# Reordered TensorE schedule between the attention rounds and the expert loop, with the router-logits matmuls of the second chunk grouped and re-gated

A Trainium2 kernel in raw Bass, reviewed for correctness before it was run.

## The reference

~~~python
import numpy as np
import jax
import jax.numpy as jnp
def _softmax(x, axis=-1):
    return jax.nn.softmax(x, axis=axis)
def _gelu(x):
    return jax.nn.gelu(x, approximate=True)
def _silu(x):
    return jax.nn.silu(x)
def _sigmoid(x):
    return jax.nn.sigmoid(x)
def _layernorm(x, axis=-1, eps=1e-05):
    m = jnp.mean(x, axis=axis, keepdims=True)
    v = jnp.var(x, axis=axis, keepdims=True)
    return (x - m) / jnp.sqrt(v + eps)
def _scatter_add(tgt, idx, src, axis=0):
    return tgt.at[idx].add(src)
def _segment_sum(src, seg, n):
    return jax.ops.segment_sum(src, seg, n)
kernel_name = 'mk_xattn_seq_d1_seqx_r8_4beb77'
def setup_inputs(seed: int=0):
    np.random.seed(seed)
    _w = jnp.asarray
    def _rec_inputs():
        import jax
        import jax.numpy as jnp
        _rk = jax.random.key(seed)
        x = -0.0002928 + 1 * jax.random.normal(jax.random.fold_in(_rk, 1), (16, 64, 128), jnp.float32)
        _lenS = 64 - jax.random.randint(jax.random.fold_in(_rk, 7), (16,), 0, max(1, 64 // 4) + 1, jnp.int32)
        _lenS2 = 64 - jax.random.randint(jax.random.fold_in(_rk, 8), (16,), 0, max(1, 64 // 4) + 1, jnp.int32)
        _ctx_1024P = jax.random.normal(jax.random.fold_in(_rk, 11), (16, 16, 128), jnp.float32)
        _ctx_1024c = jax.random.dirichlet(jax.random.fold_in(_rk, 511), 0.3 * jnp.ones((16,), jnp.float32), (16, 64))
        _ctx_1024t = jnp.einsum('bsk,bkd->bsd', _ctx_1024c, _ctx_1024P)
        _ctx_1024t = _ctx_1024t * jax.lax.rsqrt(jnp.mean(jnp.square(_ctx_1024t)) + 1e-12) * 0.953939
        ctx_1024 = -1.39393e-06 + 0.999914 * (_ctx_1024t + 0.3 * jax.random.normal(jax.random.fold_in(_rk, 611), (16, 64, 128), jnp.float32))
        return (x, ctx_1024)
    x, ctx_1024 = _rec_inputs()
    def _L0_xattn_setup():
        import jax, jax.numpy as jnp
        import numpy as np
        B, S, SE, D, H, FF, E, K = (2, 256, 256, 128, 16, 512, 8, 2)
        HD = D // H
        def _layernorm(x, g, b):
            m = x.mean(-1, keepdims=True)
            v = ((x - m) ** 2).mean(-1, keepdims=True)
            return (x - m) / jnp.sqrt(v + 1e-05) * g + b
        def _attn(q_in, k_in, v_in, wq, bq, wk, bk, wv, bv, wo, bo, causal):
            Bq, Sq, Dm = q_in.shape
            Sk = k_in.shape[1]
            Q = (q_in @ wq + bq).reshape(Bq, Sq, H, HD)
            Kp = (k_in @ wk + bk).reshape(Bq, Sk, H, HD)
            V = (v_in @ wv + bv).reshape(Bq, Sk, H, HD)
            scores = jnp.einsum('bqhd,bkhd->bhqk', Q, Kp) / jnp.sqrt(jnp.float32(HD))
            if causal:
                mask = jnp.tril(jnp.ones((Sq, Sk), bool))
                scores = jnp.where(mask, scores, -jnp.inf)
            a = jax.nn.softmax(scores, axis=-1)
            o = jnp.einsum('bhqk,bkhd->bqhd', a, V).reshape(Bq, Sq, Dm)
            return o @ wo + bo
        def _moe(x, rw, rb, w1, b1, w2, b2):
            T = x.shape[0] * x.shape[1]
            xf = x.reshape(T, D)
            router_weights = jax.nn.softmax(xf @ rw + rb, axis=-1)
            topw, topi = jax.lax.top_k(router_weights, K)
            topw = jax.nn.softmax(topw, axis=-1)
            combine = jnp.zeros((T, E), xf.dtype).at[jnp.arange(T)[:, None], topi].add(topw)
            h = jax.nn.gelu(jnp.einsum('td,edf->etf', xf, w1) + b1[:, None, :], approximate=False)
            eo = jnp.einsum('etf,efd->etd', h, w2) + b2[:, None, :]
            out = jnp.einsum('etd,te->td', eo, combine)
            return out.reshape(x.shape)
        key = jax.random.key(seed)
        ks = jax.random.split(key, 32)
        w = lambda k, shape: jax.random.normal(k, shape, jnp.float32) * 0.02
        inp = {'x': jax.random.normal(ks[0], (B, S, D), jnp.float32), 'encoder_output': jax.random.normal(ks[1], (B, SE, D), jnp.float32), 'sa_wq': w(ks[2], (D, D)), 'sa_bq': jnp.zeros((D,), jnp.float32), 'sa_wk': w(ks[3], (D, D)), 'sa_bk': jnp.zeros((D,), jnp.float32), 'sa_wv': w(ks[4], (D, D)), 'sa_bv': jnp.zeros((D,), jnp.float32), 'sa_wo': w(ks[5], (D, D)), 'sa_bo': jnp.zeros((D,), jnp.float32), 'ca_wq': w(ks[6], (D, D)), 'ca_bq': jnp.zeros((D,), jnp.float32), 'ca_wk': w(ks[7], (D, D)), 'ca_bk': jnp.zeros((D,), jnp.float32), 'ca_wv': w(ks[8], (D, D)), 'ca_bv': jnp.zeros((D,), jnp.float32), 'ca_wo': w(ks[9], (D, D)), 'ca_bo': jnp.zeros((D,), jnp.float32), 'ln1_g': jnp.ones((D,), jnp.float32), 'ln1_b': jnp.zeros((D,), jnp.float32), 'ln2_g': jnp.ones((D,), jnp.float32), 'ln2_b': jnp.zeros((D,), jnp.float32), 'ln3_g': jnp.ones((D,), jnp.float32), 'ln3_b': jnp.zeros((D,), jnp.float32), 'router_w': w(ks[10], (D, E)), 'router_b': jnp.zeros((E,), jnp.float32), 'e_w1': w(ks[11], (E, D, FF)), 'e_b1': jnp.zeros((E, FF), jnp.float32), 'e_w2': w(ks[12], (E, FF, D)), 'e_b2': jnp.zeros((E, D), jnp.float32)}
        return inp
    _L0_xattn_all = _L0_xattn_setup()
    _L0_xattn_in = {k: v for k, v in _L0_xattn_all.items() if k in ('sa_wq', 'sa_bq', 'sa_wk', 'sa_bk', 'sa_wv', 'sa_bv', 'sa_wo', 'sa_bo', 'ca_wq', 'ca_bq', 'ca_wk', 'ca_bk', 'ca_wv', 'ca_bv', 'ca_wo', 'ca_bo', 'ln1_g', 'ln1_b', 'ln2_g', 'ln2_b', 'ln3_g', 'ln3_b', 'router_w', 'router_b', 'e_w1', 'e_b1', 'e_w2', 'e_b2')}
    del _L0_xattn_all
    return {'x': x, 'ctx_1024': ctx_1024, 'L0_xattn_sa_wq': _L0_xattn_in['sa_wq'], 'L0_xattn_sa_bq': _L0_xattn_in['sa_bq'], 'L0_xattn_sa_wk': _L0_xattn_in['sa_wk'], 'L0_xattn_sa_bk': _L0_xattn_in['sa_bk'], 'L0_xattn_sa_wv': _L0_xattn_in['sa_wv'], 'L0_xattn_sa_bv': _L0_xattn_in['sa_bv'], 'L0_xattn_sa_wo': _L0_xattn_in['sa_wo'], 'L0_xattn_sa_bo': _L0_xattn_in['sa_bo'], 'L0_xattn_ca_wq': _L0_xattn_in['ca_wq'], 'L0_xattn_ca_bq': _L0_xattn_in['ca_bq'], 'L0_xattn_ca_wk': _L0_xattn_in['ca_wk'], 'L0_xattn_ca_bk': _L0_xattn_in['ca_bk'], 'L0_xattn_ca_wv': _L0_xattn_in['ca_wv'], 'L0_xattn_ca_bv': _L0_xattn_in['ca_bv'], 'L0_xattn_ca_wo': _L0_xattn_in['ca_wo'], 'L0_xattn_ca_bo': _L0_xattn_in['ca_bo'], 'L0_xattn_ln1_g': _L0_xattn_in['ln1_g'], 'L0_xattn_ln1_b': _L0_xattn_in['ln1_b'], 'L0_xattn_ln2_g': _L0_xattn_in['ln2_g'], 'L0_xattn_ln2_b': _L0_xattn_in['ln2_b'], 'L0_xattn_ln3_g': _L0_xattn_in['ln3_g'], 'L0_xattn_ln3_b': _L0_xattn_in['ln3_b'], 'L0_xattn_router_w': _L0_xattn_in['router_w'], 'L0_xattn_router_b': _L0_xattn_in['router_b'], 'L0_xattn_e_w1': _L0_xattn_in['e_w1'], 'L0_xattn_e_b1': _L0_xattn_in['e_b1'], 'L0_xattn_e_w2': _L0_xattn_in['e_w2'], 'L0_xattn_e_b2': _L0_xattn_in['e_b2']}
def reference(x, ctx_1024, L0_xattn_sa_wq, L0_xattn_sa_bq, L0_xattn_sa_wk, L0_xattn_sa_bk, L0_xattn_sa_wv, L0_xattn_sa_bv, L0_xattn_sa_wo, L0_xattn_sa_bo, L0_xattn_ca_wq, L0_xattn_ca_bq, L0_xattn_ca_wk, L0_xattn_ca_bk, L0_xattn_ca_wv, L0_xattn_ca_bv, L0_xattn_ca_wo, L0_xattn_ca_bo, L0_xattn_ln1_g, L0_xattn_ln1_b, L0_xattn_ln2_g, L0_xattn_ln2_b, L0_xattn_ln3_g, L0_xattn_ln3_b, L0_xattn_router_w, L0_xattn_router_b, L0_xattn_e_w1, L0_xattn_e_b1, L0_xattn_e_w2, L0_xattn_e_b2):
    import jax
    import jax.numpy as jnp
    def _L0_xattn_ref(x, encoder_output, sa_wq, sa_bq, sa_wk, sa_bk, sa_wv, sa_bv, sa_wo, sa_bo, ca_wq, ca_bq, ca_wk, ca_bk, ca_wv, ca_bv, ca_wo, ca_bo, ln1_g, ln1_b, ln2_g, ln2_b, ln3_g, ln3_b, router_w, router_b, e_w1, e_b1, e_w2, e_b2):
        import jax, jax.numpy as jnp
        import numpy as np
        B, S, SE, D, H, FF, E, K = (2, 256, 256, 128, 16, 512, 8, 2)
        HD = D // H
        def _layernorm(x, g, b):
            m = x.mean(-1, keepdims=True)
            v = ((x - m) ** 2).mean(-1, keepdims=True)
            return (x - m) / jnp.sqrt(v + 1e-05) * g + b
        def _attn(q_in, k_in, v_in, wq, bq, wk, bk, wv, bv, wo, bo, causal):
            Bq, Sq, Dm = q_in.shape
            Sk = k_in.shape[1]
            Q = (q_in @ wq + bq).reshape(Bq, Sq, H, HD)
            Kp = (k_in @ wk + bk).reshape(Bq, Sk, H, HD)
            V = (v_in @ wv + bv).reshape(Bq, Sk, H, HD)
            scores = jnp.einsum('bqhd,bkhd->bhqk', Q, Kp) / jnp.sqrt(jnp.float32(HD))
            if causal:
                mask = jnp.tril(jnp.ones((Sq, Sk), bool))
                scores = jnp.where(mask, scores, -jnp.inf)
            a = jax.nn.softmax(scores, axis=-1)
            o = jnp.einsum('bhqk,bkhd->bqhd', a, V).reshape(Bq, Sq, Dm)
            return o @ wo + bo
        def _moe(x, rw, rb, w1, b1, w2, b2):
            T = x.shape[0] * x.shape[1]
            xf = x.reshape(T, D)
            router_weights = jax.nn.softmax(xf @ rw + rb, axis=-1)
            topw, topi = jax.lax.top_k(router_weights, K)
            topw = jax.nn.softmax(topw, axis=-1)
            combine = jnp.zeros((T, E), xf.dtype).at[jnp.arange(T)[:, None], topi].add(topw)
            h = jax.nn.gelu(jnp.einsum('td,edf->etf', xf, w1) + b1[:, None, :], approximate=False)
            eo = jnp.einsum('etf,efd->etd', h, w2) + b2[:, None, :]
            out = jnp.einsum('etd,te->td', eo, combine)
            return out.reshape(x.shape)
        x = _layernorm(x + _attn(x, x, x, sa_wq, sa_bq, sa_wk, sa_bk, sa_wv, sa_bv, sa_wo, sa_bo, True), ln1_g, ln1_b)
        x = _layernorm(x + _attn(x, encoder_output, encoder_output, ca_wq, ca_bq, ca_wk, ca_bk, ca_wv, ca_bv, ca_wo, ca_bo, False), ln2_g, ln2_b)
        x = _layernorm(x + _moe(x, router_w, router_b, e_w1, e_b1, e_w2, e_b2), ln3_g, ln3_b)
        return x
    x = _L0_xattn_ref(x, ctx_1024, L0_xattn_sa_wq, L0_xattn_sa_bq, L0_xattn_sa_wk, L0_xattn_sa_bk, L0_xattn_sa_wv, L0_xattn_sa_bv, L0_xattn_sa_wo, L0_xattn_sa_bo, L0_xattn_ca_wq, L0_xattn_ca_bq, L0_xattn_ca_wk, L0_xattn_ca_bk, L0_xattn_ca_wv, L0_xattn_ca_bv, L0_xattn_ca_wo, L0_xattn_ca_bo, L0_xattn_ln1_g, L0_xattn_ln1_b, L0_xattn_ln2_g, L0_xattn_ln2_b, L0_xattn_ln3_g, L0_xattn_ln3_b, L0_xattn_router_w, L0_xattn_router_b, L0_xattn_e_w1, L0_xattn_e_b1, L0_xattn_e_w2, L0_xattn_e_b2)
    return x
_drawn_inputs = setup_inputs
def setup_inputs(seed=0):
    import zlib
    import numpy as np
    out = dict(_drawn_inputs(seed))
    spreads = {'L0_xattn_sa_bq': (0.0, 0.8),
     'L0_xattn_sa_bk': (0.0, 2.0),
     'L0_xattn_sa_bv': (0.0, 0.1),
     'L0_xattn_sa_bo': (0.0, 0.1),
     'L0_xattn_ca_bq': (0.0, 2.0),
     'L0_xattn_ca_bk': (0.0, 2.0),
     'L0_xattn_ca_bv': (0.0, 0.311),
     'L0_xattn_ca_bo': (0.0, 0.1),
     'L0_xattn_ln1_g': (1.0, 0.2),
     'L0_xattn_ln1_b': (0.0, 0.1),
     'L0_xattn_ln2_g': (1.0, 0.2),
     'L0_xattn_ln2_b': (0.0, 0.1),
     'L0_xattn_ln3_g': (1.0, 0.2),
     'L0_xattn_ln3_b': (0.0, 0.1),
     'L0_xattn_router_b': (0.0, 0.1),
     'L0_xattn_e_b1': (0.0, 0.517),
     'L0_xattn_e_b2': (0.0, 0.1)}
    factors = {'L0_xattn_sa_wq': 8.0,
     'L0_xattn_sa_wk': 8.0,
     'L0_xattn_sa_wv': 3.289,
     'L0_xattn_ca_wq': 8.0,
     'L0_xattn_ca_wk': 8.0}
    for name, (base, spread) in spreads.items():
        noise = np.random.default_rng([zlib.crc32(name.encode()), seed]).standard_normal(out[name].shape)
        drawn = base * np.exp(spread * noise) if base else spread * noise
        out[name] = jnp.asarray(drawn.astype(out[name].dtype))
    for name, factor in factors.items():
        out[name] = (out[name] * factor).astype(out[name].dtype)
    return out
~~~

## The kernel before

This version failed with a data race:

~~~text
PsumBankConflict: PSUM bank conflict (core 0): Activation READ(act_ps) and the earlier PE WRITE(act_ps) both use PSUM bank 6, partitions 0-31, and nothing orders them: the earlier instruction is PE instruction #550 and engine Activation is only synchronized with PE instructions through #549. Two engines may not access one 2048-byte PSUM bank within the same 32-partition quadrant at the same time, reads included and whether or not their bytes overlap (here partitions 0-127 on PE and 0-127 on Activation): the bank is one single-ported RAM per partition and the hardware does not arbitrate. On trn2 the NEFF runs to completion and NRT reports TRAINIUM_NC_ERROR_TYPE_PSUM_COLLISION (NRT_EXEC_COMPLETED_WITH_ERR, code 1004), a colliding read can return corrupted data and a colliding Activation or DVE write is mostly dropped; measured for every pairing of a PE write, an Activation read or write and a DVE read or write in one block, clean across quadrants and across banks. Order the two with a semaphore wait, or put them on different banks. (neuron-cc's scheduler fences such pairs, in a pass concourse does not run; Tile serializes the accesses to each PSUM bank.)
Prior Instruction I-1888 :  PE Matmult wait:S[yT_ready]>=13 out=[dt.float32@act_ps_set+288:[[512, 128], [1, 8]]] in=[dt.float32@rw_sb_set:[[8, 128], [1, 8]], dt.float32@yT_set+1536:[[2048, 128], [1, 128]]] start_tensor_calc=True stop_tensor_calc=True tile_size=(128, 128) tile_position=(0, 0) 
[cut]
~~~

Parts that the change does not touch are left out, as marked.

~~~python
from contextlib import ExitStack
import concourse.bass as bass
from concourse import mybir
F32 = mybir.dt.float32
F32R = mybir.dt.float32r
BF16 = mybir.dt.bfloat16
ALU = mybir.AluOpType
ACT = mybir.ActivationFunctionType
AX = mybir.AxisListType
P = 128
D = 128
SEQ = 64
HEADS = 16
HD = D // HEADS
EPS = 1e-5
MASKED = -1e30
def build_decoder_layer(nc, x, ctx, sa, ca, ln, router_w, router_b, w1, b1, w2, b2, out):
    NSEQ = x.shape[0]
    TILES = NSEQ * SEQ // P
    UNITS = 2 * TILES
    E, _, FF = w1.shape
    FC = FF // P
    CH = 512
    CHUNKS = TILES * P // CH
    TPC = CH // P
    STEPS = CHUNKS * E
    SCALE = float(HD) ** -0.5
    HP = HEADS // 2
    SW = HEADS * SEQ
    SETW = 2 * TPC * SW
# ... lines 31 to 36 left out
    with ExitStack() as stack:
        def sb(name, shape, dt=F32):
            return stack.enter_context(nc.sbuf_tensor(name, shape, dt))
        def ps(name, shape):
            return stack.enter_context(nc.psum_tensor(name, shape, F32))
        def sem(name):
            return stack.enter_context(nc.semaphore(name))
# ... lines 44 to 47 left out
        LOGITS = 256
        x_sb = sb("x_sb", [P, TILES, D])
        keysT = sb("keysT", [P, 2, NSEQ, SEQ])
        VW = 4 * HD + 2
# ... lines 52 to 94 left out
        def early_sb(name, shape):
            return early.enter_context(nc.sbuf_tensor(name, shape, F32))
# ... lines 97 to 136 left out
        mv_ready, veps_ready, rstd_ready = sem("mv_ready"), sem("veps_ready"), sem("rstd_ready")
        xn_ready, xnT_ready, yT_ready = sem("xn_ready"), sem("xnT_ready"), sem("yT_ready")
        res0_ready, gx_ready, res_ready = sem("res0_ready"), sem("gx_ready"), sem("res_ready")
        w1_hi_ready, w1_lo_ready = sem("w1_hi_ready"), sem("w1_lo_ready")
        y2T_hi_ready, y2T_lo_ready = sem("y2T_hi_ready"), sem("y2T_lo_ready")
        logits_ready, logits_used, rchain, r_exp_in, r_exp = sem("logits_ready"), sem("logits_used"), sem("rchain"), sem("r_exp_in"), sem("r_exp")
        gate_parts_ready = sem("gate_parts_ready")
        gateT_ready, gate_rows_ready, gate_all_ready = sem("gateT_ready"), sem("gate_rows_ready"), sem("gate_all_ready")
# ... lines 145 to 155 left out
        OPENING = [n for n, o in enumerate(side) if o[4] is None]
        def side_bank(n):
            if side[n][4] is not None:
                return scores_ps[:, (side[n][4] + 1) % 2, 0, :]
            return scores_ps[:, n // 2, n % 2, :] if n < 4 else probsT_ps[:, n - 4, :]
        def read_count(n):
            who = side[n][3]
            return (pro_act if who == "act" else pro_dve), sum(o[3] == who for o in side[:n + 1])
        def product(what, a, part):
            return next(n for n, o in enumerate(side) if o[:3] == (what, a, part))
# ... lines 166 to 168 left out
        ACT_HEADS = 6
        PARTS = [(c * TPC, TPC) for c in range(CHUNKS - 1)] + [(TILES - TPC, TPC // 2), (TILES - TPC // 2, TPC // 2)]
        LATE = len(PARTS) - 1
        def summed_bank(p):
            return probsT_ps[:, (E - 1) % 2, :] if p < LATE - 1 else scores_ps[:, 0, p - LATE + 1, :]
        cast_bank = [dve_ps, act_ps]
        def up_bank(n):
# ... lines 176 to 179 left out
        def _(sp):
# ... lines 181 to 239 left out
            for e in range(E):
                if e < 2:
                    sp.wait_ge(w1_lo_ready, E - 1 + e)
                else:
                    sp.wait_ge(w2_lo_ready, e - 1)
                sp.dma_start(w1_raw[:, e % 2, :].rearrange("p (k d) -> p k d", d=D), w2_v[:, e, :, :]).then_inc(w2_in[e], 16)
# ... lines 246 to 250 left out
        def _(act):
            def side_read(n):
# ... lines 253 to 256 left out
                if what == "T":
                    nc.scalar.copy(srcT[:, a, part * 512:part * 512 + 512], side_bank(n)).then_inc(pro_act, 1)
                else:
                    act.wait_ge(col_in[f"bk{a}"], 16)
                    nc.scalar.activation(
# ... lines 262 to 287 left out
            def yT_copy(t):
                u = t - 4
                if u >= 0:
# ... lines 291 to 294 left out
                    nc.scalar.activation(yT[:, n, tile * P:(tile + 1) * P], act_ps[:, 0:P], ACT.Identity,
                                         bias=col[f"b{n}"][:], scale=col[f"g{n}"][:]).then_inc(yT_ready, 1)
            def weighed_copy(t):
                u = t - 2
# ... lines 299 to 344 left out
                probsT_copy(t)
                side_stage(t)
                exponentials(t)
                w1_leading(t)
            def router_exp(c, i):
                tiles = slice(c * TPC, (c + 1) * TPC)
                act.wait_ge(r_exp_in, 2 * c + i + 1)
                if i == 0:
                    nc.scalar.activation(r_buf[:, 2, tiles], r_buf[:, 1, tiles], ACT.Exp).then_inc(r_exp, 1)
                else:
                    nc.scalar.activation(r_one[:, 4, tiles], r_one[:, 3, tiles], ACT.Exp).then_inc(r_exp, 1)
            def leading(n):
                act.wait_ge(gelu_ready, n + 1)
                if n >= 2 * FC:
                    act.wait_ge(down_ready, n // FC - 1)
                nc.scalar.copy(h_hi[:, n % (2 * FC), :], h_raw[:, n % 4, :]).then_inc(h_hi_ready, 1)
            def gelu(n):
                act.wait_ge(up_ready, n + 1)
                if n >= 4:
                    act.wait_ge(h_lo_ready, n - 3)
                i = n % NB1
                nc.scalar.activation(h_raw[:, n % 4, :], up_bank(n), ACT.Gelu,
                                     bias=bias_cols[:, i:i + 1]).then_inc(gelu_ready, 1)
                if n >= 1:
                    leading(n - 1)
            def gate_copy(g):
                act.wait_ge(gate_cast, g + 1)
                if g >= 2:
                    act.wait_ge(term_ready, g - 1)
                nc.scalar.copy(gate_all[:, g % 2, :], cast_bank[g % 2][:, :]).then_inc(gate_all_ready, 1)
            def rows_copy(c):
                act.wait_ge(gateT_ready, c + 1)
                nc.scalar.copy(gate_rows[:, c * CH:(c + 1) * CH], cast_bank[0][0:2 * E, :]).then_inc(gate_rows_ready, 1)
            mixedT_copy(UNITS)
            router_exp(0, 0)
            weighed_copy(UNITS)
            probsT_copy(UNITS)
            yT_copy(UNITS)
            weighed_copy(UNITS + 1)
            mixedT_copy(UNITS + 1)
            router_exp(0, 1)
            gelu(0)
            gelu(1)
            yT_copy(UNITS + 1)
            gelu(2)
            gelu(3)
            mixedT_copy(UNITS + 2)
            gelu(4)
            yT_copy(UNITS + 2)
            rows_copy(0)
            gelu(5)
            gelu(6)
            gate_copy(0)
            gelu(7)
            yT_copy(UNITS + 3)
            for g in range(2, STEPS):
                for n in range(g * FC, (g + 1) * FC):
                    gelu(n)
                gate_copy(g - 1)
                if g + 2 < E:
                    w2_leading(g + 2)
                if g in (EXP1_STEP, EXP2_STEP):
                    router_exp(1, int(g == EXP2_STEP))
                if g == ROWS_STEP:
                    rows_copy(1)
            leading(STEPS * FC - 1)
            gate_copy(STEPS - 1)
        @block.tensor
        def _(pe):
            src_sb = [x_sb, ctx_sb]
            def side_product(n):
                what, a, part, who, rnd = side[n]
                bank = side_bank(n)
                if what == "T":
                    pe.wait_ge(src_in[a][part], 16)
                    for j in range(4):
                        mm = nc.tensor.transpose(bank[:, j * P:(j + 1) * P], src_sb[a][:, part * 4 + j, :], ident[:])
                elif what == "K":
                    s, v = read_count(product("T", a, part))
                    pe.wait_ge(s, v)
                    pe.wait_ge(w_in[a, "k"], 16)
                    mm = nc.tensor.matmul(bank, wqkvo[a, "k"][:], srcT[:, a, part * 512:part * 512 + 512],
                                          start=True, stop=True)
                else:
                    s, v = read_count(product("T", a, part // 2))
                    pe.wait_ge(s, v)
                    pe.wait_ge(w_in[a, "v"], 16)
                    for j in range(4):
                        b = part * 4 + j
                        for r in range(2):
                            mm = nc.tensor.matmul(bank[r * SEQ:(r + 1) * SEQ, j * D:(j + 1) * D],
                                                  srcT[:, a, b * SEQ:(b + 1) * SEQ], wqkvo[a, "v"][:],
                                                  start=True, stop=True)
                mm.then_inc(pro_ready, 1)
            def q_product(u):
                a, tile = u // TILES, u % TILES
                pe.wait_ge(w_in[a, "q"], 16)
                if a == 0:
                    rhs = srcT[:, 0, tile * P:(tile + 1) * P]
                    if tile % TPC == 0:
                        s, v = read_count(product("T", 0, tile // TPC))
                        pe.wait_ge(s, v)
                else:
                    pe.wait_ge(yT_ready, tile + 1)
                    rhs = yT[:, 0, tile * P:(tile + 1) * P]
                nc.tensor.matmul(act_ps[:, 0:P], wqkvo[a, "q"][:], rhs, start=True, stop=True).then_inc(q_ready, 1)
            pe.wait_ge(consts, 2)
            for n in OPENING[:3]:
                side_product(n)
            q_product(0)
            for n in OPENING[3:]:
                side_product(n)
            pe.wait_ge(consts, 4)
            def scores(t, half):
                if t >= UNITS:
                    return
                slot = t % 2
                a, s = t // TILES, t // TPC
                if half == 0:
                    pe.wait_ge(q_used, t + 1)
                    if s == 0:
                        pe.wait_ge(spread_act, ACT_HEADS)
                        pe.wait_ge(spread_dve, HEADS - ACT_HEADS)
                    else:
                        pe.wait_ge(keys_in[s], 16 * HEADS)
                    if t < 2:
                        for n in OPENING[2 * t:2 * t + 2]:
                            pe.wait_ge(*read_count(n))
                    else:
                        pe.wait_ge(shifted, t - 1)
                        if t >= 3:
                            pe.wait_ge(weighed_ready, t - 2)
                    if side_of(t - 1) is not None:
                        pe.wait_ge(*read_count(side_of(t - 1)))
                o = scores_ps[:, slot, half, :]
                if a == 0:
                    nc.tensor.matmul(o, ident_bf[:], mask_bf[:], start=True, stop=False, skip_group_check=True)
                for b in range(2):
                    mm = nc.tensor.matmul(
                        o[b * SEQ:(b + 1) * SEQ, :], qT[:, slot, b * SEQ:(b + 1) * SEQ],
                        keys_bd[:, s % 2, 2 * (t % TPC) + b, half * HP:(half + 1) * HP, :],
                        start=(a == 1), stop=True, skip_group_check=True)
                if half == 1:
                    mm.then_inc(scores_ready, 1)
            def mixed_transpose(t):
                u, w = t - 4, t - 3
                if 0 <= w < UNITS:
                    pe.wait_ge(mixed_ready, w + 1)
                    if u - 1 >= 0:
                        pe.wait_ge(yT_ready, u)
                    nc.tensor.transpose(act_ps[:, 0:P], mixed[:, w % 2, :], ident[:]).then_inc(mixedT_ready, 1)
            def project(t):
                w = t - 3
                if 0 <= w < UNITS:
                    pe.wait_ge(mixedT_used, w + 1)
                    pe.wait_ge(w_in[w // TILES, "o"], 16)
                    nc.tensor.matmul(dve_ps[:, 0:D], mixedT[:, w % 2, :], wqkvo[w // TILES, "o"][:],
                                     start=True, stop=True).then_inc(proj_ready, 1)
            def xn_transpose(t):
                u = t - 4
                if u >= 0:
                    pe.wait_ge(xn_ready, u + 1)
                    nc.tensor.transpose(act_ps[:, 0:P], xn[:, u % 2, :], ident[:]).then_inc(xnT_ready, 1)
            def side_stage(t):
                if side_of(t) is not None:
                    if t >= 1:
                        pe.wait_ge(shifted, t)
                    else:
                        for n in OPENING[2:4]:
                            pe.wait_ge(*read_count(n))
                    side_product(side_of(t))
            def weigh(t):
                v, other = t - 2, (t + 1) % 2
                if 0 <= v < UNITS:
                    a, tile = v // TILES, v % TILES
                    pe.wait_ge(probsT_copied, 2 * v + 2)
                    pe.wait_ge(pro_dve, read_count(product("V", a, tile // 2))[1])
                    pe.wait_ge(shifted, min(t, UNITS))
                    for hp in range(HP):
                        r = (hp % 2) * SEQ
                        mm = nc.tensor.matmul(
                            scores_ps[r:r + VW, other, 1, (hp // 2) * P:(hp // 2 + 1) * P],
                            vals[:, a, tile, hp, :], probsT[:, v % 2, hp * P:(hp + 1) * P], start=True, stop=True)
                    mm.then_inc(pv_ready, 1)
            def queries(t):
                u, w = t - 4, t - 3
                if t + 1 < UNITS:
                    if u >= 0:
                        pe.wait_ge(yT_ready, u + 1)
                    elif w >= 0:
                        pe.wait_ge(mixedT_used, w + 1)
                    if t == B1_ROUND:
                        pe.wait_ge(bias_in, 16 * 2)
                        nc.tensor.transpose(act_ps[:, 128:128 + NB1 + E], bias_rows[:],
                                            ident[0:NB1 + E, 0:NB1 + E]).then_inc(biasT_ready, 1)
                    q_product(t + 1)
            def probs_transpose(t):
                p = t - 1
                if 0 <= p < UNITS:
                    pe.wait_ge(probs_ready, p + 1)
                    for half in range(2):
                        if p >= 1:
                            pe.wait_ge(probsT_copied, 2 * p - 1 + half)
                        else:
                            pe.wait_ge(*read_count(OPENING[4 + half]))
                        for j in range(4):
                            hp = half * 4 + j
                            mm = nc.tensor.transpose(probsT_ps[:, half, j * P:(j + 1) * P],
                                                     probs[:, p % 2, hp * P:(hp + 1) * P], ident[:])
                        mm.then_inc(probsT_ready, 1)
            def logits(t):
                u = t - 4
                if u >= TILES:
                    tile = u % TILES
                    if u == TILES:
                        pe.wait_ge(small_in, 16 * 4)
                        pe.wait_ge(bias_done, 1)
                    pe.wait_ge(yT_ready, u + 1)
                    if t + 1 < UNITS:
                        pe.wait_ge(q_used, t + 2)
                    mm = nc.tensor.matmul(act_ps[:, LOGITS + tile * E:LOGITS + (tile + 1) * E],
                                          yT[:, 1, tile * P:(tile + 1) * P], rw_sb[:], start=True, stop=True)
                    if tile % TPC == TPC - 1:
                        mm.then_inc(logits_ready, 1)
            def weighed_transpose(t):
                v, w = t - 2, t - 3
                if 0 <= v < UNITS:
                    pe.wait_ge(weighed_ready, v + 1)
                    if w >= 0:
                        pe.wait_ge(summed_ready, w + 1)
                    for r in range(4):
                        mm = nc.tensor.transpose(dve_ps[:, r * P:(r + 1) * P], weighed[:, v % 2, r * P:(r + 1) * P], ident[:])
                    mm.then_inc(weighedT_ready, 1)
            for t in range(UNITS):
                scores(t, 0)
                mixed_transpose(t)
                scores(t, 1)
                project(t)
                xn_transpose(t)
                side_stage(t)
                weigh(t)
                queries(t)
                probs_transpose(t)
                weighed_transpose(t)
                logits(t)
            def up(n):
                c, e, k = n // FC // E, n // FC % E, n % FC
                pe.wait_ge(w1_lo_ready, e + 1)
                pe.wait_ge(y2T_lo_ready, (c + 1) * TPC)
                if n < 2:
                    pe.wait_ge(shifted, UNITS - 1 + n)
                elif n < 4:
                    pe.wait_ge(weighed_ready, UNITS + 2 - n)
                else:
                    pe.wait_ge(gelu_ready, n - FC + 1)
                f = slice(k * P, (k + 1) * P)
                tok = slice(c * CH, (c + 1) * CH)
                nc.tensor.matmul(up_bank(n), w1_hi[:, e, f], y2T_hi[:, tok], start=True, stop=False)
                nc.tensor.matmul(up_bank(n), w1_hi[:, e, f], y2T_lo[:, tok], start=False, stop=False)
                nc.tensor.matmul(up_bank(n), w1_lo[:, e, f], y2T_hi[:, tok], start=False, stop=True).then_inc(up_ready, 1)
            def down(g):
                e = g % E
                pe.wait_ge(w2_lo_ready, e + 1)
                if g >= 2:
                    pe.wait_ge(term_ready, g - 1)
                if g == E + 1:
                    pe.wait_ge(accT_used, 1)
                halves = 2 if g == STEPS - 1 else 1
                for half in range(halves):
                    t = slice(half * CH // 2, (half + 1) * CH // 2) if halves == 2 else slice(0, CH)
                    if half == 1:
                        pe.wait_ge(term_ready, g)
                    for k in range(FC):
                        n = g * FC + k
                        pe.wait_ge(h_lo_ready, n + 1)
                        for i, (w, h) in enumerate(((w2_hi, h_hi), (w2_lo, h_hi), (w2_hi, h_lo))):
                            mm = nc.tensor.matmul(probsT_ps[:, (g + half) % 2, t], w[:, e, k, :], h[:, n % (2 * FC), t],
                                                  start=(k == 0 and i == 0), stop=(k == FC - 1 and i == 2))
                    mm.then_inc(down_ready, 1)
            def cast_gate(g):
                c, e = g // E, g % E
                if g == 0:
                    pe.wait_ge(select_ready, 1)
                if g == 1:
                    pe.wait_ge(yT_ready, UNITS)
                    pe.wait_ge(logits_used, CHUNKS)
                if g >= 2:
                    pe.wait_ge(gate_all_ready, g - 1)
                pe.wait_ge(gate_rows_ready, 1 if g < ROWS_STEP else CHUNKS)
                nc.tensor.matmul(cast_bank[g % 2][:, :], select[:, e, :], gate_rows[:, c * CH:(c + 1) * CH],
                                 start=True, stop=True).then_inc(gate_cast, 1)
            def transpose_sum(p):
                i, n = PARTS[p]
                pe.wait_ge(acc_ready, {LATE: STEPS + 1, LATE - 1: STEPS}.get(p, (p + 1) * E))
                for j in range(n):
                    mm = nc.tensor.transpose(summed_bank(p)[:, j * P:(j + 1) * P],
                                             acc[:, (i + j) * P:(i + j + 1) * P], ident[:])
                mm.then_inc(accT_ready, 1)
            def gate_transpose(c):
                pe.wait_ge(gate_parts_ready, 2 * (c + 1))
                if c == 0:
                    pe.wait_ge(summed_ready, UNITS)
                else:
                    pe.wait_ge(gate_all_ready, ROWS_STEP - 1)
                for j in range(TPC):
                    mm = nc.tensor.transpose(cast_bank[0][0:2 * E, j * P:(j + 1) * P],
                                             gate_parts[:, c * TPC + j].bitcast(F32).rearrange("p n e -> p (n e)"), ident[:])
                mm.then_inc(gateT_ready, 1)
            pe.wait_ge(logits_used, 1)
            mixed_transpose(UNITS)
            weigh(UNITS)
            project(UNITS)
            probs_transpose(UNITS)
            xn_transpose(UNITS)
            weighed_transpose(UNITS)
            up(0)
            weigh(UNITS + 1)
            up(1)
            mixed_transpose(UNITS + 1)
            logits(UNITS)
            project(UNITS + 1)
            up(2)
            xn_transpose(UNITS + 1)
            weighed_transpose(UNITS + 1)
            logits(UNITS + 1)
            up(3)
            mixed_transpose(UNITS + 2)
            up(4)
            project(UNITS + 2)
            xn_transpose(UNITS + 2)
            logits(UNITS + 2)
            gate_transpose(0)
            up(5)
            up(6)
            cast_gate(0)
            up(7)
            down(0)
            xn_transpose(UNITS + 3)
            logits(UNITS + 3)
            for g in range(2, STEPS + 1):
                if g < STEPS:
                    for n in range(g * FC, (g + 1) * FC):
                        up(n)
                cast_gate(g - 1)
                down(g - 1)
                if g == ROWS_STEP:
                    gate_transpose(1)
                if g == E + 1:
                    transpose_sum(0)
            transpose_sum(1)
            transpose_sum(2)
        @block.vector
        def _(dve):
            def side_read(n):
                what, a, part, who, _ = side[n]
                if who != "dve":
                    return
                dve.wait_ge(pro_ready, n + 1)
                if what == "T":
                    nc.vector.tensor_copy(srcT[:, a, part * 512:part * 512 + 512], side_bank(n)).then_inc(pro_dve, 1)
                    return
                dve.wait_ge(bv_in[a], 16)
                dve.wait_ge(vals_zeroed[a], 3)
                for par in range(2):
                    r = slice(par * SEQ, (par + 1) * SEQ)
                    for b in range(2):
                        src = side_bank(n)[r, :].rearrange("p (t b h r d) -> p t b h r d", t=2, b=2, h=HP, r=2)[:, :, b, :, par, :]
                        bias = bc[f"bv{a}"][r, :].rearrange("p (h r d) -> p h r d", h=HP, r=2)[:, :, par, :]
                        bias = bias.unsqueeze(1).broadcast_to((SEQ, 2, HP, HD))
                        c = (b * 2 + par) * HD
                        ins = nc.vector.tensor_tensor(vals[r, a, part * 2:part * 2 + 2, :, c:c + HD], src, bias, ALU.add)
                ins.then_inc(pro_dve, 1)
            def zero_vals(a):
                nc.vector.memset(vals[:, a].rearrange("p t h v -> p (t h v)"), 0.0).then_inc(vals_zeroed[a], 1)
                dve.wait_ge(vals_zeroed[a], 1)
                for par in range(2):
                    nc.vector.memset(vals[par * SEQ:(par + 1) * SEQ, a, :, :, 4 * HD + par], 1.0).then_inc(vals_zeroed[a], 1)
            zero_vals(0)
            side_read(0)
            dve.wait_ge(pro_act, 2)
            dve.wait_ge(consts, 1)
            for h in range(ACT_HEADS, HEADS):
                nc.vector.tensor_scalar(keys_bd[:, 0, :, h, :], keysT[:, 0, 0:8, :], own_head[:, h:h + 1], None,
                                        ALU.mult).then_inc(spread_dve, 1)
            side_read(4)
            side_read(5)
            def residual(t):
                w = t - 3
                if 0 <= w < UNITS:
                    n, tile = w // TILES, w % TILES
                    dve.wait_ge(proj_ready, w + 1)
                    if w == 0:
                        dve.wait_ge(res0_ready, 1)
                    if n == 1:
                        dve.wait_ge(res_ready, tile + 1)
                    nc.vector.tensor_tensor(summed[:, w % 2, :], dve_ps[:, 0:D], res[:, n, tile, :],
                                            ALU.add).then_inc(summed_ready, 1)
                    dve.wait_ge(summed_ready, w + 1)
                    nc.vector.bn_stats(stats[:, w % 2, :], summed[:, w % 2, :]).then_inc(stats_ready, 1)
                    dve.wait_ge(stats_ready, w + 1)
                    nc.vector.bn_aggr(mv[:, w % 2, :], stats[:, w % 2, :]).then_inc(mv_ready, 1)
                    dve.wait_ge(mv_ready, w + 1)
                    nc.vector.tensor_scalar(veps[:, w % 2:w % 2 + 1], mv[:, w % 2, 1:2], EPS, None,
                                            ALU.add).then_inc(veps_ready, 1)
            def maximum(t):
                if t < UNITS:
                    dve.wait_ge(scores_ready, t + 1)
                    nc.vector.tensor_reduce(top[:, t % 2, :],
                                            scores_ps[:, t % 2].rearrange("p a (h k) -> p (a h) k", k=SEQ),
                                            AX.X, ALU.max).then_inc(max_ready, 1)
            def side_stage(t):
                if side_of(t) is not None:
                    side_read(side_of(t))
            def shift(t):
                if t < UNITS:
                    dve.wait_ge(max_ready, t + 1)
                    if t >= 2:
                        dve.wait_ge(probsT_ready, 2 * (t - 1))
                    nc.vector.tensor_tensor(
                        probs[:, t % 2, :].rearrange("p (h k) -> p h k", k=SEQ),
                        scores_ps[:, t % 2].rearrange("p a (h k) -> p (a h) k", k=SEQ),
                        top[:, t % 2, :].unsqueeze(2).broadcast_to((P, HEADS, SEQ)), ALU.subtract).then_inc(shifted, 1)
            def normalise(t):
                w = t - 3
                if 0 <= w < UNITS:
                    dve.wait_ge(rstd_ready, w + 1)
                    if w >= 2:
                        dve.wait_ge(xnT_ready, w - 1)
                        dve.wait_ge(gx_ready, min(w - 1, TILES))
                    nc.vector.tensor_scalar(xn[:, w % 2, :], summed[:, w % 2, :], mv[:, w % 2, 0:1],
                                            rstd[:, w % 2:w % 2 + 1], ALU.subtract, ALU.mult).then_inc(xn_ready, 1)
            def mix(t):
                u = t - 2
                if 0 <= u < UNITS:
                    dve.wait_ge(weighedT_ready, u + 1)
                    wt = dve_ps[:].rearrange("p (h x) -> p h x", x=SEQ)
                    nc.vector.reciprocal(rsum[:, u % 2, :].rearrange("p (h r) -> p h r", r=2),
                                         wt[:, :, 4 * HD:4 * HD + 2]).then_inc(rsum_ready, 1)
                    dve.wait_ge(rsum_ready, u + 1)
                    if u >= 2:
                        dve.wait_ge(mixedT_ready, u - 1)
                    for b in range(2):
                        q = slice(b * SEQ, (b + 1) * SEQ)
                        ins = nc.vector.tensor_tensor(
                            mixed[q, u % 2, :].rearrange("p (h r d) -> p h r d", h=HP, r=2),
                            wt[q, :, b * 2 * HD:(b + 1) * 2 * HD].rearrange("p h (r d) -> p h r d", r=2),
                            rsum[q, u % 2, :].rearrange("p (h r) -> p h r", r=2).unsqueeze(3).broadcast_to((SEQ, HP, 2, HD)),
                            ALU.mult)
                    ins.then_inc(mixed_ready, 1)
            for t in range(UNITS):
                maximum(t)
                residual(t)
                side_stage(t)
                shift(t)
                mix(t)
                if t == 1:
                    zero_vals(1)
                normalise(t)
            count = [0]
            def link(ins):
                count[0] += 1
                ins.then_inc(rchain, 1)
                dve.wait_ge(rchain, count[0])
            def over_experts(v):
                return v.unsqueeze(2).broadcast_to((P, TPC, E))
            def router_views(c):
                t = slice(c * TPC, (c + 1) * TPC)
                return [r_buf[:, i, t] for i in range(9)] + [r_one[:, i, t] for i in range(8)]
            ranks = rank[:].unsqueeze(1).broadcast_to((P, TPC, E))
            def router_logits(c):
                lg, sh, ex, pr, key, pick1, left, pick2, tmp, lmax, lsum, m1, dif, e21, den, gate1, gate2 = router_views(c)
                dve.wait_ge(logits_ready, c + 1)
                dve.wait_ge(small_in, 16 * 4)
                first = LOGITS + c * TPC * E
                nc.vector.tensor_tensor(lg, act_ps[:, first:first + TPC * E].rearrange("p (t e) -> p t e", e=E),
                                        rb_bc[:].unsqueeze(1).broadcast_to((P, TPC, E)), ALU.add).then_inc(logits_used, 1)
                dve.wait_ge(logits_used, c + 1)
                link(nc.vector.tensor_reduce(lmax, lg, AX.X, ALU.max))
                nc.vector.tensor_tensor(sh, lg, over_experts(lmax), ALU.subtract).then_inc(r_exp_in, 1)
            def router_picks(c):
                lg, sh, ex, pr, key, pick1, left, pick2, tmp, lmax, lsum, m1, dif, e21, den, gate1, gate2 = router_views(c)
                dve.wait_ge(r_exp, 2 * c + 1)
                link(nc.vector.tensor_reduce(lsum, ex, AX.X, ALU.add))
                link(nc.vector.reciprocal(den, lsum))
                link(nc.vector.tensor_tensor(pr, ex, over_experts(den), ALU.mult))
                link(nc.vector.tensor_reduce(m1, pr, AX.X, ALU.max))
                def pick(src, most, chosen):
                    link(nc.vector.tensor_tensor(key, src, over_experts(most), ALU.is_equal))
                    link(nc.vector.tensor_tensor(key, key, ranks, ALU.mult))
# ... lines 834 to 861 left out
            def add_expert(g):
                c, e = g // E, g % E
                dve.wait_ge(gate_all_ready, g + 1)
                halves = 2 if g == STEPS - 1 else 1
                if e > 0:
                    dve.wait_ge(acc_ready, g)
                for half in range(halves):
# ... lines 869 to 875 left out
                    dve.wait_ge(term_ready, g + half + 1)
                    nc.vector.tensor_tensor(acc[:, tok], term[:, g % 2, t], (yT[:, 1] if e == 0 else acc)[:, tok],
                                            ALU.add).then_inc(acc_ready, 1)
            l3 = [0]
# ... lines 880 to 951 left out
        def _(pool):
# ... lines 953 to 1007 left out
            for u in range(UNITS):
# ... lines 1009 to 1012 left out
                if n == 0:
# ... lines 1014 to 1018 left out
                    nc.gpsimd.tensor_tensor(w1_lo[:, tile, :], w1_raw[:, tile % 2, :], w1_hi[:, tile, :].bitcast(F32),
                                            ALU.subtract).then_inc(w1_lo_ready, 1)
                else:
                    pool.wait_ge(yT_ready, u + 1)
                    c = slice(tile * P, (tile + 1) * P)
                    nc.gpsimd.tensor_copy(y2T_hi[:, c], yT[:, 1, c]).then_inc(y2T_hi_ready, 1)
# ... lines 1025 to 1050 left out
_NAMES = ["x", "ctx_1024"] + [
# ... lines 1052 to 1054 left out
def kernel(**inputs):
# ... lines 1056 to 1060 left out
    for name in _NAMES:
        a = np.ascontiguousarray(inputs[name])
        arrays[f"in_{name}"] = a
        ap[name.replace("L0_xattn_", "")] = nc.dram_tensor(
            f"in_{name}", a.shape, mybir.dt.from_np(a.dtype), kind="ExternalInput").ap()
    shape = inputs["x"].shape
    out = nc.dram_tensor("out_0", shape, F32, kind="ExternalOutput").ap()
# ... lines 1068 to 1074 left out
~~~

## The change

The change removes the collision on the shared `act_ps` bank by issuing the last four router-logits matmuls together, after the final normalised tile has been transposed and copied out. The wait that protects the first chunk's logits moves into the first tail transpose that overwrites their bank. That lets `weigh(UNITS)` and `up(0)` start earlier. The remaining first-expert products are spread between the transposes and projections, so that TensorE has work while the other engines drain the last attention units.

~~~diff
--- before.py
+++ after.py
@@ -491,8 +491,10 @@
                 if 0 <= w < UNITS:
                     pe.wait_ge(mixed_ready, w + 1)
                     if u - 1 >= 0:
                         pe.wait_ge(yT_ready, u)
+                    if t == UNITS:
+                        pe.wait_ge(logits_used, 1)
                     nc.tensor.transpose(act_ps[:, 0:P], mixed[:, w % 2, :], ident[:]).then_inc(mixedT_ready, 1)
             def project(t):
                 w = t - 3
                 if 0 <= w < UNITS:
@@ -558,9 +560,9 @@
                     tile = u % TILES
                     if u == TILES:
                         pe.wait_ge(small_in, 16 * 4)
                         pe.wait_ge(bias_done, 1)
-                    pe.wait_ge(yT_ready, u + 1)
+                    pe.wait_ge(yT_ready, u + 1 if t < UNITS else UNITS)
                     if t + 1 < UNITS:
                         pe.wait_ge(q_used, t + 2)
                     mm = nc.tensor.matmul(act_ps[:, LOGITS + tile * E:LOGITS + (tile + 1) * E],
                                           yT[:, 1, tile * P:(tile + 1) * P], rw_sb[:], start=True, stop=True)
@@ -649,38 +651,37 @@
                 for j in range(TPC):
                     mm = nc.tensor.transpose(cast_bank[0][0:2 * E, j * P:(j + 1) * P],
                                              gate_parts[:, c * TPC + j].bitcast(F32).rearrange("p n e -> p (n e)"), ident[:])
                 mm.then_inc(gateT_ready, 1)
-            pe.wait_ge(logits_used, 1)
+            weigh(UNITS)
+            up(0)
             mixed_transpose(UNITS)
-            weigh(UNITS)
+            probs_transpose(UNITS)
             project(UNITS)
-            probs_transpose(UNITS)
             xn_transpose(UNITS)
             weighed_transpose(UNITS)
-            up(0)
             weigh(UNITS + 1)
             up(1)
             mixed_transpose(UNITS + 1)
-            logits(UNITS)
+            up(2)
             project(UNITS + 1)
-            up(2)
+            up(3)
             xn_transpose(UNITS + 1)
             weighed_transpose(UNITS + 1)
-            logits(UNITS + 1)
-            up(3)
+            up(4)
             mixed_transpose(UNITS + 2)
-            up(4)
+            up(5)
             project(UNITS + 2)
             xn_transpose(UNITS + 2)
-            logits(UNITS + 2)
             gate_transpose(0)
-            up(5)
             up(6)
             cast_gate(0)
             up(7)
             down(0)
             xn_transpose(UNITS + 3)
+            logits(UNITS)
+            logits(UNITS + 1)
+            logits(UNITS + 2)
             logits(UNITS + 3)
             for g in range(2, STEPS + 1):
                 if g < STEPS:
                     for n in range(g * FC, (g + 1) * FC):
~~~

## The check

The check is the build for the chip, then a run in the instruction-level simulator with its race detector on. The run must end, and the outputs must be finite and agree with the reference within bounds. The ways it can end:

A. it passes
B. a data race: two accesses to the same memory (SBUF, PSUM or DRAM) that nothing orders, a PSUM bank conflict among them
C. a semaphore race: a wait that different increments can meet, or an increment or clear that is not ordered with a wait and can change what the wait sees
D. deadlock or hang: instructions wait on each other for ever, whether the build finds the cycle, the simulator stops, or the run times out
E. NaN or inf turns up in an output or on the way
F. wrong values: finite, but they differ from the reference by more than the check allows
G. a read of memory that was never written or still holds another tile's data, or an access out of bounds
H. the build refuses the kernel: no space, an operand or instruction that the hardware rules do not allow, or a check of the builder such as low-precision accumulation
I. the chip stops the program with an error

## The review, before the run

Sizes: TILES=8, UNITS=16, E=8, FC=4, TPC=4, CHUNKS=2, STEPS=16. Only TensorE's order and two waits change. The ScalarE, VectorE and GpSimd streams are as before.

**`act_ps` (one bank), the bank that failed.** The PSUM page of the Trainium skill says that accesses by two engines to one bank and quadrant collide whatever columns they touch, so every pair must be ordered.
- `mixed_transpose(16)` overwrites the bank after `yT_ready`>=12 and the new `logits_used`>=1. Both `yT_copy(15)` and VectorE's read of the first logits are finished.
- `xn_transpose(16)`, `(17)` and `(18)` each follow a `project` that waits for `mixedT_used` 14, 15 and 16.
- `mixed_transpose(17)` and `(18)` wait for `yT_ready` 13 and 14.
- `xn_transpose(19)` waits only for `xn_ready`, and the removed `logits(18)` used to wait for `yT_ready` 15 just before it. The cover is now indirect. `cast_gate(0)` waits for `gate_rows_ready`>=1, which `rows_copy(0)` raises after `yT_copy(18)` on in-order ScalarE.
- `logits(16..19)` wait for `yT_ready`>=UNITS, so `yT_copy(19)` has read the bank. The conditional parses as `(u + 1) if t < UNITS else UNITS`.
- `cast_gate(1)` waits for `logits_used`>=CHUNKS, hence for VectorE's read of tiles 4..7.

**`scores_ps`.** The waits in `up` and the slots in `weigh` imply that `up(0..3)` use [0,0], [1,0], [0,1], [1,1].
- `weigh(16)` waits for `shifted` 16, which also frees [0,0] for `up(0)`. It also waits for the last V read, so no side product is left in that bank.
- `up(2)` waits for `weighed_ready` 16 and `up(3)` for 15, matching `weigh(17)` in [0,1] and `weigh(16)` in [1,1].
- `up(4..7)` wait for `gelu_ready` 1..4.

**`dve_ps` and `probsT_ps`.**
- Each `project` follows a `mixed_transpose` that waited for `mixed_ready`.
- Each `weighed_transpose` waits for `summed_ready`, and `gate_transpose(0)` waits for 16.
- `probs_transpose(16)` waits for `probsT_copied` 29 and 30. `weigh(17)` waits for 32, before `down(0)` reuses the banks.

**Deadlock.** Only waits that moved ahead of an increment, or whose count rose, matter; the raised `yT_ready` count stands after `xn_transpose(19)`, the last transpose it needs.
- `up(0)` now precedes `xn_transpose(16)` and needs `y2T_lo_ready` 4. That covers units 8..11, whose `yT_ready` 12 is already met. It is safe if GpSimd forms the low part in the same iteration as `y2T_hi`; those lines are cut. A one-iteration lag would need `yT_ready` 13 and close a cycle.
- `up(2)` before `project(17)` needs `weighed_copy(17)`. That sits behind `yT_copy(16)`, whose `xnT_ready` 13 was issued earlier.
- `up(4)` before `mixed_transpose(18)` needs `gelu(0)`, behind `mixedT_copy(17)` and `router_exp(0, 1)`. Visible VectorE waits on `mixedT_ready` reach only 14, so count 16 is not needed there.
- `up(5)` before `project(18)` needs `gelu(1)`, which follows from `up(1)`.
- `cast_gate(0)` needs ScalarE past `gelu(4)`, which needs `up_ready` 5 and `h_lo_ready` 1. This requirement is unchanged.
- `logits_ready` still rises at tiles 3 and 7, the second time still after `xn_transpose(19)`. `router_logits(1)` sees the same order.

**SBUF reuse.** `mixed_transpose(17)` completes after the same set of earlier TensorE work as before, so ScalarE reaches `gelu(0)` with the same knowledge. `yT[:, 1]` and `rw_sb` were already live until `logits(19)`.

**Accumulation and numerics.** Each logits matmul has start and stop set and its own eight columns. No arithmetic changes. `yT_ready` and `logits_used` each have one producing engine in the visible lines, so the altered waits are not ambiguous.

**Least trust.** The early `up(0)` against the cut GpSimd lines comes first. Next is the part of the tail beyond the old failure, which the failing run may never have reached.

A 74%, B 9%, C 2%, D 9%, E 1%, F 3%, G 1%, H 0.5%, I 0.5%

Forecast: A

## The result

The version passed the check.

## Why

The earlier failure is the main evidence. Its TensorE write goes to `act_ps_set+288`, and 288 = `LOGITS` 256 + 4·8, so it is tile 4. The stationary operand at `yT_set+1536` is half 1, tile 4, and the wait `S[yT_ready]>=13` is u+1 for u=12. The write is therefore the old `logits(UNITS)`.

In the old order that call stood right after `mixed_transpose(UNITS + 1)`. ScalarE's order is `weighed_copy(UNITS + 1)`, then `mixedT_copy(UNITS + 1)`. The copy was released by the transpose, which fits "only synchronized with PE instructions through #549". The logits matmul #550 then wrote the same bank with nothing ordering it against that read. The copy's body is left out, so its identity is inferred from the order.

**Second-chunk logits against ScalarE.** All four calls now follow `xn_transpose(UNITS + 3)` and wait for `yT_ready` at `u + 1 if t < UNITS else UNITS`, which is 16. `yT_copy(UNITS + 3)` has u=15 and makes the sixteenth increment, so its read of `act_ps` is over. ScalarE's next use of the bank in the lines shown is `gate_copy(1)`, behind `cast_gate(1)`. Had the threshold stayed `u + 1`, `logits(16)` would have waited for 13 only and written beside `yT_copy(19)`, the old fault at a new place (not run).

**First-chunk logits against VectorE.** `mixed_transpose(UNITS)` is the first tail write to `act_ps`, and it now carries `pe.wait_ge(logits_used, 1)`. Its `yT_ready` wait of 12 says nothing of VectorE's read of columns 256 to 287. Without the new line the transpose could have met that read in one bank, despite writing only columns 0 to 127 (not run). `weigh(16)` and `up(0)`, which went ahead of the guard, do not write `act_ps` if the bank map is as inferred below.

**Last transpose.** With `logits(18)` gone from before it, `xn_transpose(19)` is covered by `cast_gate(0)`. That call waits for `gate_rows_ready`, raised by `rows_copy(0)`, which stands after `yT_copy(UNITS + 2)` on ScalarE. Moving `xn_transpose(19)` above `cast_gate(0)` would leave no visible wait on that read (not run).

**Second-chunk logits against the gate cast.** `cast_gate(1)` reuses the whole bank and waits for `yT_ready` 16 and `logits_used` 2. The second increment follows VectorE's read, which waits for `logits_ready` 2, raised at tile 7 in `logits(19)`.

**Banks of `scores_ps`.** `weigh(16)` writes [1,1] and `weigh(17)` writes [0,1]. `up(0)` and `up(1)` wait for `shifted` 15 and 16, and `up(2)` and `up(3)` for `weighed_ready` 16 and 15. `up_bank` is left out, so the map is inferred from these waits.

**No cycle.** `up(2)` needs `weighed_copy(17)`, behind `yT_copy(16)`, whose transpose is issued earlier. `up(4)` needs `gelu(0)`, which precedes `mixedT_copy(UNITS + 2)` on ScalarE. `up(5)` needs `gelu(1)`, fed by `up(1)`. `up(0)` needs `y2T_lo_ready` 4; GpSimd's hi copy for tile 3 waits for `yT_ready` 12, already met.

The pass shows that the left-out lines close no cycle, but not by which wait each of them is satisfied. It also does not separate the two changed waits from the regrouping.

## On a chip

No chip run is shown. The PSUM page of the Trainium skill says the hardware does not arbitrate a bank shared by two engines and ends with status 1004, so on a chip `act_ps` depends on the same semaphore chain that the race detector accepted. Nothing shown says whether the chip's Exp and Gelu results stay within the same bounds.

## The review in hindsight

The forecast was right. The step that decided it was listing every writer of `act_ps` in the new tail order and naming the ScalarE or VectorE read each one follows, with counts. It noticed that taking `logits(18)` away left `xn_transpose(19)` without a direct wait, and closed that with `cast_gate(0)` and `rows_copy(0)`.

There are two real but small flaws. The review never decoded the printed message. The offset 288 and the wait of 13 name `logits(16)`, and the position of that call after `mixed_transpose(17)` shows which pattern had to disappear. Doing so would have turned "the bank that failed" into a direct argument that the failing pair, its ScalarE copy inferred from the order, is gone.

It also says the old `logits(18)` waited "just before" `xn_transpose(19)`. In the old list `gate_transpose(0)`, `up(5)`, `up(6)`, `cast_gate(0)`, `up(7)` and `down(0)` stood between the two, so the cover through `cast_gate(0)` already existed there.

Its least-trusted place, `up(0)` against the left-out GpSimd lines, could not be closed by reading. The run closed it.

## What to carry to other kernels

When instructions that share one PSUM bank are reordered, list every access to the bank in the new order and name the wait that ends the previous engine's access, because disjoint columns do not help. A threshold that grows with the trip, such as `u + 1`, belongs to one place in the order; when the calls are grouped later, check that it, or another wait, covers the last reader before the group. Check also what a removed or moved call was ordering for the instructions after it. Decode offsets and wait values in a race message into a call and a trip before judging the repair.
